# A change to a kernel

A Trainium2 kernel in raw Bass. Each change is traced through the code before it is run; then its result is given, and at the end why.

## The inputs

From the reference program:

~~~python
kernel_name = 'mk_early_fusion_d2_tok_img768_r4_ed4753'
~~~

The reference program's inputs, by name, type and shape:

~~~text
x: float32 [2, 32, 128, 128]
txt: float32 [2, 32, 192]
L0_tok_conv_w: float32 [128, 32, 8, 8]
L0_tok_conv_b: float32 [128]
L0_tok_ln1_g: float32 [2, 128]
L0_tok_ln1_b: float32 [2, 128]
L0_tok_qkv_w: float32 [2, 128, 1536]
L0_tok_out_w: float32 [2, 512, 128]
L0_tok_out_b: float32 [2, 128]
L0_tok_ln2_g: float32 [2, 128]
L0_tok_ln2_b: float32 [2, 128]
L0_tok_ff1_w: float32 [2, 128, 512]
L0_tok_ff1_b: float32 [2, 512]
L0_tok_ff2_w: float32 [2, 512, 128]
L0_tok_ff2_b: float32 [2, 128]
L0_tok_lnf_g: float32 [128]
L0_tok_lnf_b: float32 [128]
L0_tok_head_w: float32 [128, 192]
L0_tok_head_b: float32 [192]
L0_attn_w_qkv: float32 [576, 192]
L0_attn_w_proj: float32 [192, 192]
L0_attn_b_proj: float32 [192]
L0_ffn_norm_w: float32 [192]
L0_ffn_router_w: float32 [8, 192]
L0_ffn_gate_w: float32 [8, 384, 192]
L0_ffn_up_w: float32 [8, 384, 192]
L0_ffn_down_w: float32 [8, 192, 384]
L1_attn_ln1_g: float32 [8, 192]
L1_attn_ln1_b: float32 [8, 192]
L1_attn_qw: float32 [8, 12, 16, 16]
L1_attn_qb: float32 [8, 12, 16]
L1_attn_kw: float32 [8, 12, 16, 16]
L1_attn_kb: float32 [8, 12, 16]
L1_attn_vw: float32 [8, 12, 16, 16]
L1_attn_vb: float32 [8, 12, 16]
L1_attn_ln2_g: float32 [8, 192]
L1_attn_ln2_b: float32 [8, 192]
L1_attn_w1: float32 [8, 768, 192]
L1_attn_b1: float32 [8, 768]
L1_attn_w2: float32 [8, 192, 768]
L1_attn_b2: float32 [8, 192]
L1_ffn_gate_weight: float32 [8, 192]
L1_ffn_w1: float32 [8, 192, 768]
L1_ffn_b1: float32 [8, 768]
L1_ffn_w2: float32 [8, 768, 192]
L1_ffn_b2: float32 [8, 192]
~~~

## The kernel

This version passes the check below. Parts that the changes do not touch are left out, as marked.

~~~python
from contextlib import ExitStack
import numpy as np
import concourse.bass as bass
from concourse import mybir
F32 = mybir.dt.float32
F32R = mybir.dt.float32r
I32 = mybir.dt.int32
ALU = mybir.AluOpType
ACT = mybir.ActivationFunctionType
AX = mybir.AxisListType
B = 2
D = 192
CH = (128, 64)
TILE = 96
NT = 3
TILES = B * NT
TOK = NT * TILE
IMG = 256
TXT = TOK - IMG
DT, T_LAYERS, T_HEADS, T_DH, T_FF = 128, 2, 8, 64, 512
INNER = T_HEADS * T_DH
# ... lines 22 to 25 left out
IC = INNER // 128
# ... lines 27 to 30 left out
HALF = D // 2
# ... lines 32 to 42 left out
C_LNF = C_T + T_LAYERS * C_T_N
# ... lines 44 to 46 left out
P_N = P_BQ + 4
M_B1 = 4
M_N = M_B1 + MLPC
def build(nc, a, out, stop=99):
# ... lines 51 to 53 left out
    def sem(name):
        return ctx.enter_context(nc.semaphore(name))
    with ctx:
        bank = ctx.enter_context(nc.psum_tensor("bank", [128, 8, 512], F32))
# ... lines 58 to 61 left out
        head16 = sb("head16", [128, 128])
# ... lines 63 to 88 left out
        NORM_A = 2 * T_LAYERS + 1
# ... lines 90 to 107 left out
        def norm_stats(dve, step, src, rows, norm, rms=False):
# ... lines 109 to 115 left out
            if rms:
                step(last)
                step(nc.vector.tensor_tensor(veps[:, :], mv[:, :, 0], mv[:, :, 0], ALU.mult))
                step(nc.vector.tensor_tensor(mv[:, :, 1], mv[:, :, 1], veps[:, :], ALU.add))
                last = nc.vector.memset(mv[:, :, 0], 0.0)
            last.then_inc(var_ready, 1)
        def norm_rstd(pool, norm, eps, n_step):
            pool.wait_ge(var_ready, norm + 1)
            nc.gpsimd.tensor_tensor(veps[:, :], mv[:, :, 1], eps[:, :], ALU.add).then_inc(pool_step, 1)
            pool.wait_ge(pool_step, n_step + 1)
            nc.gpsimd.tensor_tensor(rstd[:, :], veps[:, :], minus_half[:, :], ALU.pow).then_inc(rstd_ready, 1)
        def norm_apply(dve, src, dst, rows, norm):
            dve.wait_ge(rstd_ready, norm + 1)
            for i in range(TILES):
                r = rows[i % NT]
                nc.vector.tensor_scalar(dst(i), src(i), mv[0:r, i, 0:1], rstd[0:r, i:i + 1],
                                        ALU.subtract, ALU.mult).then_inc(normed, 1)
# ... lines 133 to 143 left out
        def turned_out(dve, tokens, chunks, base, gain=None, shift=None, first=4):
            for b in range(B):
                for c in range(chunks):
# ... lines 147 to 149 left out
                    if gain is None:
                        ins = nc.vector.tensor_copy(xT[0:n, c, b, 0:tokens], src)
                    elif shift is None:
                        ins = nc.vector.tensor_scalar(xT[0:n, c, b, 0:tokens], src, gain(c), None, ALU.mult)
                    else:
                        ins = nc.vector.tensor_scalar(xT[0:n, c, b, 0:tokens], src, gain(c), shift(c),
                                                      ALU.mult, ALU.add)
# ... lines 157 to 164 left out
        p_cols = sb("p_cols", [128, P_N])
# ... lines 166 to 168 left out
        l_qkv_w = sb("l_qkv_w", [128, 2, 3 * HALF])
# ... lines 170 to 175 left out
        T_TILES = T_LAYERS * TILES
# ... lines 177 to 181 left out
        t_qkv_w = tb("t_qkv_w", [128, T_LAYERS, 3 * INNER])
        t_out_w = tb("t_out_w", [128, T_LAYERS, IC, DT])
        t_ff1_w = tb("t_ff1_w", [128, T_LAYERS, T_FF])
        t_ff2_w = tb("t_ff2_w", [128, T_LAYERS, FC, DT])
        t_head_w = tb("t_head_w", [128, D])
        t_rows = tb("t_rows", [TILE, T_LAYERS * 2 * DT + D])
# ... lines 188 to 192 left out
        tkT = tb("tkT", [128, IC, B, IMG])
        tqT = tb("tqT", [128, IC, B, IMG])
        tctx = tb("tctx", [128, B, IC, 128])
        tq_max = tb("tq_max", [TILE, TILES, T_HEADS])
        tq_sum = tb("tq_sum", [TILE, TILES, T_HEADS])
        tk_max = tb("tk_max", [128, IC, B])
        tk_sum = tb("tk_sum", [128, IC, B])
        tk_rec = tb("tk_rec", [128, IC, B])
# ... lines 201 to 220 left out
        tctx_done = sem("tctx_done")
        tctx_ready = sem("tctx_ready")
        tatt_done = sem("tatt_done")
# ... lines 224 to 231 left out
        def tokenizer_sync(sp):
# ... lines 233 to 238 left out
            sp.dma_start(t_rows[:, :], a["t_rows"].to_broadcast([TILE, T_LAYERS * 2 * DT + D])).then_inc(t_w_in[1], 16)
# ... lines 240 to 244 left out
        def tokenizer_tensor(pe):
# ... lines 246 to 259 left out
            for l in range(T_LAYERS):
                turn(pe, xn, T_ROWS, 1, normed, 2 * l * TILES)
                pe.wait_ge(t_w_in[0], 16)
                for which, signal in ((0, tq_done), (2, tv_done)):
                    for i in range(TILES):
                        b, j = divmod(i, NT)
                        if i == 0 and which == 0:
                            pe.wait_ge(xT_ready, turn_base(2 * l, 0) + B)
                        if which == 0 and i >= 4:
                            pe.wait_ge(tq_maxed, l * TILES + i - 3)
                        if which == 2:
# ... lines 271 to 274 left out
                        nc.tensor.matmul(bank[0:T_ROWS[j], i % 4, :], xT[:, 0, b, j * TILE:j * TILE + T_ROWS[j]],
                                         t_qkv_w[:, l, which * INNER:(which + 1) * INNER],
                                         start=True, stop=True).then_inc(signal, 1)
                for c in range(IC):
# ... lines 279 to 281 left out
                for i in range(TILES):
# ... lines 283 to 288 left out
                    for c in range(IC):
                        if j == 0:
                            pe.wait_ge(tk_exp, (l * B + b) * IC + c + 1)
# ... lines 292 to 294 left out
                for c in range(IC):
                    if c == 0:
                        pe.wait_ge(tk_exp, (l + 1) * B * IC)
# ... lines 298 to 305 left out
                for b in range(B):
                    for c in range(IC):
                        if b == 1:
                            pe.wait_ge(tctx_ready, l * B * IC + c + 1)
# ... lines 310 to 314 left out
                        last.then_inc(tctx_done, 1)
                for c in range(IC):
                    pe.wait_ge(tqT_ready, l * IC + c + 1)
                    pe.wait_ge(tctx_ready, l * B * IC + IC + c + 1)
# ... lines 319 to 321 left out
                    last.then_inc(tatt_done, 1)
                pe.wait_ge(t_w_in[1], 32)
                for i in range(TILES):
                    b, j = divmod(i, NT)
                    r = T_ROWS[j]
                    if i == 0:
                        pe.wait_ge(tatt_ready, (l + 1) * IC)
                    if i >= 4:
                        pe.wait_ge(x_attn, l * TILES + i - 3)
                    for c in range(IC):
                        last = nc.tensor.matmul(bank[0:r, i % 4, 0:DT], tqT[:, c, b, j * TILE:j * TILE + r],
                                                t_out_w[:, l, c, :], start=(c == 0), stop=(c == IC - 1))
# ... lines 334 to 351 left out
            turn(pe, xn, T_ROWS, 1, normed, 2 * T_LAYERS * TILES)
            pe.wait_ge(xT_ready, turn_base(2 * T_LAYERS, 0) + B)
# ... lines 354 to 360 left out
        def tokenizer_scalar(act):
# ... lines 362 to 365 left out
            for l in range(T_LAYERS):
# ... lines 367 to 370 left out
                for i in range(TILES):
                    act.wait_ge(tv_done, l * TILES + i + 1)
                    nc.scalar.activation(tok_tile(tv, i), bank[0:T_ROWS[i % NT], i % 4, :], ACT.Copy).then_inc(tv_copied, 1)
                for b in range(B):
                    for c in range(IC):
                        act.wait_ge(tk_maxed, l * IC + c + 1)
# ... lines 377 to 379 left out
                for i in range(TILES):
                    act.wait_ge(tk_turned, l * TILES + i + 1)
                    nc.scalar.activation(tok_tile(tk, i), bank[0:T_ROWS[i % NT], i % 4, :], ACT.Copy).then_inc(tk_ready, 1)
                for c in range(IC):
                    act.wait_ge(tq_turned, l * IC + c + 1)
                    nc.scalar.activation(tqT[:, c, :, :].rearrange("p b n -> p (b n)"), bank[:, 4 + c, :],
                                         ACT.Copy).then_inc(tqT_ready, 1)
                for c in range(IC):
                    act.wait_ge(tatt_done, l * IC + c + 1)
                    nc.scalar.activation(tqT[:, c, :, :].rearrange("p b n -> p (b n)"), bank[:, 4 + c, :],
                                         ACT.Copy).then_inc(tatt_ready, 1)
# ... lines 391 to 394 left out
        def tokenizer_pool(pool):
            for n in range(2 * T_LAYERS + 1):
                norm_rstd(pool, n, eps5, n)
        def tokenizer_vector(dve):
# ... lines 399 to 408 left out
            for l in range(T_LAYERS):
# ... lines 410 to 413 left out
                for i in range(TILES):
# ... lines 415 to 418 left out
                    nc.vector.tensor_tensor(tok_tile(tq, i).rearrange("p (h d) -> p h d", h=T_HEADS), q,
                                            tq_max[0:r, i, :].unsqueeze(2).to_broadcast([r, T_HEADS, T_DH]),
                                            ALU.subtract).then_inc(tq_maxed, 1)
                for c in range(IC):
                    dve.wait_ge(tkT_done, l * IC + c + 1)
                    nc.vector.tensor_reduce(tk_max[:, c, :], bank[:, 4 + c, :].rearrange("p (b n) -> p b n", b=B),
                                            AX.X, ALU.max, negate=True).then_inc(tk_maxed, 1)
                for i in range(TILES):
# ... lines 427 to 429 left out
                    step(nc.vector.tensor_reduce(tq_max[0:r, i, :], q, AX.X, ALU.add))
                    step(nc.vector.reciprocal(tq_sum[0:r, i, :], tq_max[0:r, i, :]))
                    nc.vector.tensor_tensor(q, q, tq_sum[0:r, i, :].unsqueeze(2).to_broadcast([r, T_HEADS, T_DH]),
                                            ALU.mult).then_inc(tq_norm, 1)
                dve.wait_ge(tk_exp, (l + 1) * B * IC)
                step(nc.vector.reciprocal(tk_rec[:, :, :], tk_sum[:, :, :]))
                for b in range(B):
                    for c in range(IC):
                        dve.wait_ge(tctx_done, (l * B + b) * IC + c + 1)
                        nc.vector.scalar_tensor_tensor(tctx[:, b, c, :], bank[:, c, 0:128], tk_rec[:, c, b:b + 1],
                                                       head64[:, :], ALU.mult, ALU.mult).then_inc(tctx_ready, 1)
                rb = l * 2 * DT
                for i in range(TILES):
                    r = T_ROWS[i % NT]
                    last = nc.vector.tensor_tensor(tok_tile(X, i), tok_tile(X, i), t_rows[0:r, rb:rb + DT], ALU.add)
                step(last)
                for i in range(TILES):
                    r = T_ROWS[i % NT]
                    dve.wait_ge(tproj_done, l * TILES + i + 1)
                    last = nc.vector.tensor_tensor(tok_tile(X, i), tok_tile(X, i), bank[0:r, i % 4, 0:DT], ALU.add)
# ... lines 450 to 455 left out
                for i in range(TILES):
                    r = T_ROWS[i % NT]
                    last = nc.vector.tensor_tensor(tok_tile(X, i), tok_tile(X, i), t_rows[0:r, rb + DT:rb + 2 * DT], ALU.add)
                step(last)
                for i in range(TILES):
                    r = T_ROWS[i % NT]
                    dve.wait_ge(tff2_done, l * TILES + i + 1)
                    nc.vector.tensor_tensor(tok_tile(X, i), tok_tile(X, i), bank[0:r, 6 + i % 2, 0:DT],
                                            ALU.add).then_inc(x_ready, 1)
                dve.wait_ge(x_ready, (l + 1) * TILES)
            norm_stats(dve, step, lambda i: tok_tile(X, i), T_ROWS, 2 * T_LAYERS)
            norm_apply(dve, lambda i: tok_tile(X, i), lambda i: xn[0:T_ROWS[i % NT], i, 0:DT], T_ROWS, 2 * T_LAYERS)
            turned_out(dve, IMG, 1, turn_base(2 * T_LAYERS, 0), lambda c: cols[:, C_LNF:C_LNF + 1],
                       lambda c: cols[:, C_LNF + 1:C_LNF + 2])
            for i in range(TILES):
                r = T_ROWS[i % NT]
                dve.wait_ge(tff2_done, T_TILES + i + 1)
                nc.vector.tensor_tensor(H[0:r, i, :], bank[0:r, i % 4, 0:D], t_rows[0:r, T_LAYERS * 2 * DT:], ALU.add).then_inc(x_ready, 1)
# ... lines 474 to 501 left out
        xB_parts = lb("xB_parts", [128, B, TOK], F32R)
        hid_parts = lb("hid_parts", [128, MLPC, B, TOK], F32R)
        layer_tensors = ExitStack()
        def rb(name, shape, dt=F32):
            return layer_tensors.enter_context(nc.sbuf_tensor(name, shape, dt))
# ... lines 507 to 512 stand in the diff
        shift_rows = rb("shift_rows", [HEADS // 2, 2, TOK], F32R)
        probs = rb("probs", [128, 4, 2, TOK])
        v_ext = rb("v_ext", [128, TILES, HEADS, 32])
        hidT = rb("hidT", [128, MLPC, TOK])
        oT = rb("oT", [128, 2, TOK])
        o_rec = rb("o_rec", [TILE, NT, 4])
        o_tmp = rb("o_tmp", [TILE, NT, 4, DH])
        layer_tensors.close()
        a_in = sem("a_in")
# ... lines 522 to 530 stand in the diff
            sp.dma_start(a_w[0:64, 1, :], a["a_w"][128:D]).then_inc(a_in, 16)
            sp.dma_start(a_proj_w[:, 0, :], a["a_proj_w"][0:128]).then_inc(a_in, 16)
            sp.dma_start(a_proj_w[0:64, 1, :], a["a_proj_w"][128:D]).then_inc(a_in, 16)
            sp.dma_start(a_row[:, :], a["a_row"].to_broadcast([TILE, D])).then_inc(a_in, 16)
        def two_chunks(out_ap, lhs, rhs):
# ... lines 536 to 538 left out
        def attn_tensor(pe):
# ... lines 540 to 552 left out
                two_chunks(bank[0:TILE, 4 + i % 4, 0:2 * D], lambda c: xT[:, c, b, j * TILE:(j + 1) * TILE],
                           lambda c: a_w[:, c, D:3 * D]).then_inc(tv_done, 1)
            for b in range(B):
                for m in range(2):
                    n = CH[m]
# ... lines 558 to 564 stand in the diff
                        nc.tensor.matmul(bank[0:n, m, 0:n], a_kv[:, i, m * 128:m * 128 + n],
                                         a_kv[:, i, D + m * 128:D + m * 128 + n], start=(j == 0), stop=(j == NT - 1))
# ... lines 567 to 581 stand in the diff
                if i >= 4:
                    pe.wait_ge(x_attn, T_TILES + i - 3)
                two_chunks(bank[0:TILE, i % 4, 0:D], lambda c: a_attT[0:CH[c], c, b, j * TILE:(j + 1) * TILE],
                           lambda c: a_proj_w[0:CH[c], c, :]).then_inc(tproj_done, 1)
        def attn_scalar(act):
            for m in range(2):
                act.wait_ge(a_q_done, m + 1)
                nc.scalar.activation(a_qT[0:CH[m], m, :, :], bank[0:CH[m], 2 * m:2 * m + 2, 0:TOK],
                                     ACT.Copy).then_inc(a_qT_ready, 1)
            for i in range(TILES):
                act.wait_ge(tv_done, T_TILES + i + 1)
# ... lines 593 to 599 stand in the diff
            def step(ins):
                linked(dve, ins)
            dve.wait_ge(txt_in, 16 * B)
            dve.wait_ge(x_ready, T_TILES + TILES)
            norm_stats(dve, step, lambda i: H[:, i, :], full, NORM_A)
# ... lines 605 to 607 left out
            step(nc.vector.tensor_tensor(H[:, :, :], H[:, :, :], a_row[:, :].unsqueeze(1).to_broadcast([TILE, TILES, D]), ALU.add))
            for i in range(TILES):
                dve.wait_ge(tv_copied, T_TILES + i + 1)
                nc.vector.scalar_tensor_tensor(a_kabs[:, i, :], a_kv[:, i, 0:D], -1.0, a_kv[:, i, 0:D],
                                               ALU.mult, ALU.max).then_inc(a_kabs_ready, 1)
            for m in range(2):
                n = CH[m]
                dve.wait_ge(a_qT_ready, m + 1)
                nc.vector.tensor_reduce(a_qsum[0:n, m, :], a_qT[0:n, m, :, :], AX.X, ALU.add, apply_absolute_value=True)
# ... lines 617 to 623 stand in the diff
                    step(nc.vector.reciprocal(a_qsum[0:n, m, b:b + 1], a_qsum[0:n, m, b:b + 1]))
# ... lines 625 to 631 stand in the diff
            dve.wait_ge(x_attn, T_TILES + TILES)
        router_in = sem("router_in")
        gate_up_in = sem("gate_up_in")
        down_in = sem("down_in")
        router_done = sem("router_done")
# ... lines 637 to 687 left out
        def input_high(act, norms):
            for b in range(B):
                for c in range(2):
                    act.wait_ge(xT_ready, turn_base(TURN_A, norms) + 2 * b + c + 1)
                    nc.scalar.activation(xB_parts[:, b, :] if c else xA_parts[:, 0, b, :], xT[:, c, b, :], ACT.Copy).then_inc(x_hi, 1)
        def input_low(dve, base):
            for b in range(B):
                dve.wait_ge(x_hi, base + 2 * b + 1)
                nc.vector.tensor_tensor(xA_parts[:, 1, b, :], xT[:, 0, b, :], xA_parts[:, 0, b, :].bitcast(F32),
                                        ALU.subtract).then_inc(x_lo, 1)
                dve.wait_ge(x_hi, base + 2 * b + 2)
                nc.vector.tensor_tensor(xB_parts[64:128, b, :], xT[64:128, 1, b, :], xB_parts[64:128, b, :].bitcast(F32),
                                        ALU.subtract).then_inc(x_lo, 1)
# ... lines 701 to 739 left out
        def mix_scalar(act):
            def weights_high(e, down):
                if down:
                    act.wait_ge(down_in, e * 16 + 16)
                    nc.scalar.activation(down_parts[:, 0, :, :], down_w[:, :, :], ACT.Copy).then_inc(w_hi, 1)
                else:
                    act.wait_ge(gate_up_in, e * 48 + 48)
                    nc.scalar.activation(gate_up_parts[:, 0, :, :], gate_up_w[:, :, :], ACT.Copy).then_inc(w_hi, 1)
            def high(e, k):
                m, b = MIDS[k]
                act.wait_ge(mid_ready, e * len(MIDS) + k + 1)
                nc.scalar.activation(hid_parts[:, m, b, :], siluT[:, m % 2, b, :], ACT.Copy).then_inc(mid_hi, 1)
# ... lines 752 to 778 left out
        def softmax8(dve, step, logits, mixture, shape):
            step(nc.vector.tensor_reduce(m_one[:, :], logits, AX.X, ALU.max))
            nc.vector.tensor_tensor(m_work[:, :, :], logits, m_one[:, :].unsqueeze(2).to_broadcast(shape),
                                    ALU.subtract).then_inc(exp8_in, 1)
            dve.wait_ge(exp8_done, mixture)
            step(nc.vector.tensor_reduce(m_one[:, :], m_work[:, :, :], AX.X, ALU.add))
            step(nc.vector.reciprocal(m_two[:, :], m_one[:, :]))
            step(nc.vector.tensor_tensor(m_p[:, :, :], m_work[:, :, :], m_two[:, :].unsqueeze(2).to_broadcast(shape), ALU.mult))
        def mix_vector(dve):
# ... lines 788 to 790 left out
            def weights_low(e, down, quarter=None):
# ... lines 792 to 795 left out
                last = nc.vector.tensor_tensor(parts[:, 1, c, n], raw[:, c, n], parts[:, 0, c, n].bitcast(F32), ALU.subtract)
                if down or quarter == 3:
                    last.then_inc(w_lo, 1)
            def low(e, k):
                m, b = MIDS[k]
                dve.wait_ge(mid_hi, e * len(MIDS) + k + 1)
                nc.vector.tensor_tensor(hid_parts[:, F1C + m, b, :], siluT[:, m % 2, b, :], hid_parts[:, m, b, :].bitcast(F32),
                                        ALU.subtract).then_inc(mid_lo, 1)
            def run(e, last):
                for k, (m, b) in enumerate(MIDS):
# ... lines 806 to 808 left out
                    nc.vector.tensor_tensor(siluT[:, m % 2, b, :], siluT[:, m % 2, b, :], bank[:, s + b.start:s + b.stop, 0:TOK],
                                            ALU.mult).then_inc(mid_ready, 1)
# ... lines 811 to 814 left out
                for i in range(TILES):
                    dve.wait_ge(down_done, e * TILES + i + 1)
                    nc.vector.scalar_tensor_tensor(H[:, i, :], bank[0:TILE, 6 + i % 2, 0:D],
                                                   m_prob[:, bass.ds(e, 1), i:i + 1].rearrange("p e i -> p (e i)")
                                                   if not last else m_prob[:, e, i:i + 1], H[:, i, :],
                                                   ALU.mult, ALU.add).then_inc(m_added, 1)
# ... lines 821 to 829 left out
            for b in range(B):
                for c in range(2):
                    dve.wait_ge(turned, turn_base(TURN_A, 1) + 2 * b + c + 1)
                    nc.vector.tensor_scalar(xT[:, c, b, :], bank[:, 4 + 2 * b + c, 0:TOK], cols[:, C_NORMW + c:C_NORMW + c + 1],
                                            None, ALU.mult).then_inc(xT_ready, 1)
# ... lines 835 to 838 left out
            step(nc.vector.tensor_tensor(H[:, :, :], H[:, :, :], m_in[:, :, :], ALU.add))
# ... lines 840 to 842 left out
            def best(src, dst):
# ... lines 844 to 846 left out
                step(nc.vector.tensor_tensor(m_work[:, :, :], m_work[:, :, :], rank, ALU.mult))
# ... lines 848 to 851 left out
            step(nc.vector.scalar_tensor_tensor(m_rest[:, :, :], m_pick[:, :, :], -2.0, m_p[:, :, :], ALU.mult, ALU.add))
            best(m_rest, m_rest)
            step(nc.vector.tensor_tensor(m_pick[:, :, :], m_pick[:, :, :], m_rest[:, :, :], ALU.add))
            step(nc.vector.tensor_tensor(m_prob[:, :, :].rearrange("p e i -> p i e"), m_p[:, :, :], m_pick[:, :, :], ALU.mult))
# ... lines 856 to 859 left out
        def pair(name):
            return [sem(f"{name}{b}") for b in range(B)]
        l_qkv_in = sem("l_qkv_in")
# ... lines 863 to 865 left out
        w2_in = sem("w2_in")
        presets = sem("presets")
        layer_link = sem("layer_link")
        l_var = pair("l_var")
        l_eps = pair("l_eps")
# ... lines 871 to 877 stand in the diff
        lo_ready = pair("lo_ready")
        q_cleared = pair("q_cleared")
        stacked = pair("stacked")
        v_done = pair("v_done")
        v_ready = pair("v_ready")
        row_scores = pair("row_scores")
        row_taken = pair("row_taken")
        shift_turned = pair("shift_turned")
        shift_copied = pair("shift_copied")
        shift_in = [[sem(f"shift_in{b}{c}") for c in range(2)] for b in range(B)]
        scores_done = pair("scores_done")
        probs_ready = pair("probs_ready")
        pv_done = pair("pv_done")
        o_copied = pair("o_copied")
        o_turned = pair("o_turned")
        o_added = pair("o_added")
        up_done1 = pair("up_done1")
        gelu_ready = pair("gelu_ready")
        down_done1 = pair("down_done1")
        r_biased = pair("r_biased")
        r_ready = pair("r_ready")
        h_layers = sem("h_layers")
        ROWS = NT * GROUPS
        QK_UNITS = 4
        PARTS = 3
# ... lines 903 to 915 stand in the diff
            def values(self, b, n, j): pass
            def row(self, b, n, u): pass
            def shift(self, b, n, c): pass
            def scores(self, b, n, k): pass
            def exps(self, b, n, k): pass
            def weigh(self, b, n, k): pass
            def collect(self, b, n, o): pass
            def turn_back(self, b, n, o): pass
            def merge(self, b, n, o): pass
            def up(self, b, n, m): pass
            def down(self, b, n, k): pass
            def load_project(self, n): pass
            def load_mlp(self, n): pass
# ... lines 929 to 935 stand in the diff
            for c in range(2):
                s.stack(b, n, c)
            for j in range(NT):
                s.values(b, n, j)
        def mlp(s, b, n):
# ... lines 941 to 949 left out
        def half(s, b, n, mlp_of, project_of):
            o = 1 - b
            for u in range(ROWS):
# ... lines 953 to 955 left out
                if mlp_of is not None:
# ... lines 957 to 970 left out
            if mlp_of is not None:
                for k in range(ROWS - DOWN_AT, DOWNS):
                    s.down(o, mlp_of, k)
            if project_of is not None:
                s.norm(o, project_of, 0)
            s.scores(b, n, 0)
            for k in range(STEPS):
                if k + 1 < STEPS:
                    s.scores(b, n, k + 1)
                s.exps(b, n, k)
                if k >= NT and k % NT == 0:
                    s.turn_back(b, n, k // NT - 1)
# ... lines 983 to 999 stand in the diff
                if k % NT == NT - 1:
                    s.collect(b, n, k // NT)
        def begin(s):
            project(s, 0, 0)
            half(s, 0, 0, None, 0)
# ... lines 1005 to 1020 left out
        def load_qkv(sp, n):
            sp.dma_start(l_qkv_w[0:HALF, :, :].rearrange("p c n -> p (c n)"), one("qkv", n)).then_inc(l_qkv_in, 16)
        def load_project_vectors(sp, n):
            sp.dma_start(p_cols[:, :], one("p_cols", n)).then_inc(l_pvec_in, 16)
# ... lines 1025 to 1034 left out
        def layers_sync_loop(sp):
            class Sync(Steps):
                def stack(self, b, n, c):
                    if c == 0:
                        sp.wait_ge(q_cleared[b], n + 1)
                    sp.wait_ge(lo_ready[b], n * QK_UNITS + 2 * c + 2)
                    picks = (slice(0, 3, 2), slice(0, 4, 3), slice(1, 3))
                    for part, pick in enumerate(picks):
                        heads = slice(c * HEADS // 2, (c + 1) * HEADS // 2)
                        sp.dma_start(qk_stack[DH * part:DH * (part + 1), b, heads, :, :].bitcast(F32),
                                     qk_parts[:, c, pick, :].bitcast(F32)).then_inc(stacked[b], 16)
# ... lines 1046 to 1079 left out
        def layers_tensor(pe):
            class Tensor(Steps):
                def turn(self, b, n, second):
                    chunks = CH if second else (HALF, HALF)
                    for j in range(NT):
                        pe.wait_ge(l_normed[b], (2 * n + second) * NT + j + 1)
                        for c in range(2):
                            last = nc.tensor.transpose(bank[0:chunks[c], SIDE + c, j * TILE:(j + 1) * TILE],
                                                       xn[:, b * NT + j, c * chunks[0]:c * chunks[0] + chunks[c]],
                                                       ident[0:TILE, 0:TILE])
                            if j == NT - 1:
# ... lines 1091 to 1103 stand in the diff
                    else:
                        pe.wait_ge(v_ready[b], n * NT + j - 1)
                    for c in range(2):
                        last = nc.tensor.matmul(bank[0:TILE, SIDE + j % 2, c * HALF:(c + 1) * HALF],
                                                pT[:, c, j * TILE:(j + 1) * TILE], l_qkv_w[:, c, 2 * HALF:3 * HALF],
                                                start=True, stop=True)
                    last.then_inc(v_done[b], 1)
# ... lines 1111 to 1164 left out
                def up(self, b, n, m):
# ... lines 1166 to 1170 left out
                    two_chunks(bank[:, SIDE + m % 2, 0:TOK], lambda c: w1[:, c, m * 128:(m + 1) * 128],
                               lambda c: xT[:, c, b, :]).then_inc(up_done1[b], 1)
                def down(self, b, n, k):
# ... lines 1174 to 1179 left out
                    for c in range(second * MLPC // 2, (second + 1) * MLPC // 2):
                        last = nc.tensor.matmul(bank[0:TILE, SIDE + j % 2, 0:D], hidT[:, c, j * TILE:(j + 1) * TILE], w2[:, c, :],
# ... lines 1182 to 1185 left out
            pe.wait_ge(presets, 4)
# ... lines 1187 to 1190 left out
        def layers_scalar(act):
            class Scalar(Steps):
                def turn(self, b, n, second):
                    if second:
                        act.wait_ge(l_mvec_in, n * 32 + 32)
                        for c in range(2):
                            r = CH[c]
# ... lines 1198 to 1203 stand in the diff
                    nc.scalar.activation(qk_parts[:, c, 2 * which, :], bank[0:HALF, SIDE + which, 0:TOK], ACT.Identity,
                                         bias=p_cols[0:HALF, P_BQ + u:P_BQ + u + 1]).then_inc(hi_ready[b], 1)
                def shift(self, b, n, c):
                    act.wait_ge(shift_turned[b], 2 * n + c + 1)
                    nc.scalar.activation(shift_rows[:, c, :], bank[0:HEADS // 2, 5, 0:TOK], ACT.Copy).then_inc(shift_copied[b], 1)
# ... lines 1209 to 1214 left out
                                             scale=float(DH) ** -0.5).then_inc(probs_ready[b], 1)
                def up(self, b, n, m):
                    if m == 0:
                        act.wait_ge(l_mvec_in, n * 32 + 32)
                    act.wait_ge(up_done1[b], n * MLPC + m + 1)
# ... lines 1220 to 1225 stand in the diff
            end(s)
        def layers_pool(pool):
            class Pool(Steps):
                def norm(self, b, n, second):
                    t = slice(b * NT, (b + 1) * NT)
                    k = 2 * n + second + 1
                    pool.wait_ge(l_var[b], k)
                    nc.gpsimd.tensor_tensor(veps[:, t], mv[:, t, 1], eps5[:, t], ALU.add).then_inc(l_eps[b], 1)
                    pool.wait_ge(l_eps[b], k)
                    nc.gpsimd.tensor_tensor(rstd[:, t], veps[:, t], minus_half[:, t], ALU.pow).then_inc(l_rstd[b], 1)
                def turn(self, b, n, second):
                    if second:
# ... lines 1238 to 1240 left out
                        nc.gpsimd.tensor_tensor(t, t, m_row[:, :].unsqueeze(1).to_broadcast([TILE, NT, D]),
                                                ALU.add).then_inc(r_biased[b], 1)
                def query(self, b, n, u):
                    if u == 0:
                        pool.wait_ge(l_turned[b], 4 * n + 2)
                        nc.gpsimd.tensor_tensor(pool_carrier[:, :], eps5[0:1, 0:1], eps5[0:1, 0:1], ALU.add)
                        nc.gpsimd.memset(qk_stack[32:STACK, b, :, 0, :].bitcast(F32), 0.0).then_inc(q_cleared[b], 1)
            nc.gpsimd.memset(v_ext[:, :, :, DH + 1:32], 0.0)
            nc.gpsimd.memset(v_ext[:, :, :, DH:DH + 1], 1.0)
            nc.gpsimd.memset(qk_stack[:, :, :, 0, :].bitcast(F32), 0.0).then_inc(presets, 1)
            pool.wait_ge(presets, 1)
            nc.gpsimd.memset(qk_stack[32:64, :, :, 1, :].bitcast(F32), 1.0).then_inc(presets, 1)
            pool.wait_ge(presets, 2)
            nc.gpsimd.memset(qk_stack[64:128, :, :, 1, :].bitcast(F32), 0.0).then_inc(presets, 1)
# ... lines 1255 to 1260 stand in the diff
            norm_rstd(pool, NORM_R, eps5, NORM_R)
            s = Pool()
            begin(s)
            with pool.Fori(0, LAYERS - 1) as n:
                body(s, n)
            end(s)
        def layers_vector(dve):
            class Vector(Steps):
# ... lines 1269 to 1276 left out
                def apply(self, b, n, second):
                    dve.wait_ge(l_rstd[b], 2 * n + second + 1)
                    for i in range(b * NT, (b + 1) * NT):
                        nc.vector.tensor_scalar(xn[:, i, :], R[:, i, :], mv[:, i, 0:1], rstd[:, i:i + 1],
                                                ALU.subtract, ALU.mult).then_inc(l_normed[b], 1)
                def turn(self, b, n, second):
                    if not second:
                        dve.wait_ge(l_pvec_in, n * 32 + 32)
# ... lines 1285 to 1291 stand in the diff
                    hi, lo = 2 * which, 2 * which + 1
                    nc.vector.scalar_tensor_tensor(qk_parts[:, c, lo, :], bank[0:HALF, SIDE + which, 0:TOK],
                                                   p_cols[0:HALF, P_BQ + u:P_BQ + u + 1], qk_parts[:, c, hi, :].bitcast(F32),
                                                   ALU.add, ALU.subtract).then_inc(lo_ready[b], 1)
                def values(self, b, n, j):
                    dve.wait_ge(v_done[b], n * NT + j + 1)
                    nc.vector.tensor_tensor(v_ext[0:TILE, b * NT + j, :, 0:DH],
                                            bank[0:TILE, SIDE + j % 2, 0:D].rearrange("p (h d) -> p h d", d=DH),
                                            p_row[:, :].rearrange("p (h d) -> p h d", d=DH), ALU.add).then_inc(v_ready[b], 1)
# ... lines 1301 to 1308 left out
                def merge(self, b, n, o):
# ... lines 1310 to 1312 left out
                    self.step(nc.vector.tensor_tensor(o_tmp[:, :, :, :], src[:, :, :, 0:DH],
                                                      o_rec[:, :, :].unsqueeze(3).to_broadcast([TILE, NT, 4, DH]), ALU.mult))
                    dst = R[:, b * NT:(b + 1) * NT, o * 64:(o + 1) * 64].rearrange("p j (h d) -> p j h d", d=DH)
                    nc.vector.tensor_tensor(dst, dst, o_tmp[:, :, :, :], ALU.add).then_inc(o_added[b], 1)
                    if o == QUADS - 1:
                        dve.wait_ge(o_added[b], n * QUADS + QUADS)
                def down(self, b, n, k):
# ... lines 1320 to 1325 left out
                    nc.vector.tensor_tensor(R[:, b * NT + j, :], R[:, b * NT + j, :], bank[0:TILE, SIDE + j % 2, 0:D],
                                            ALU.add).then_inc(r_ready[b], 1)
# ... lines 1328 to 1344 left out
            nc.vector.tensor_tensor(H[:, :, :], H[:, :, :], R[:, :, :], ALU.add).then_inc(h_layers, 1)
# ... lines 1346 to 1395 left out
        def mix2_tensor(pe):
# ... lines 1397 to 1422 left out
            with pe.Fori(0, E2) as e:
# ... lines 1424 to 1433 left out
                for i in range(TILES):
                    b, j = divmod(i, NT)
                    tokens = slice(j * TILE, (j + 1) * TILE)
                    for c in range(H2C):
# ... lines 1438 to 1443 left out
                        for x, w in ((hid_parts, 0), (hid_parts, 1), (hid2_low, 0)):
                            last = nc.tensor.matmul(bank[0:TILE, TILE_BANKS[i], 0:D], x[:, c, b, tokens], down2_parts[:, w, c, :],
                                                    start=(c == 0 and x is hid_parts and w == 0),
                                                    stop=(c == H2C - 1 and x is hid2_low))
                    last.then_inc(down2_done, 1)
        def mix2_scalar(act):
            def weights_high(e, down):
                if down:
                    act.wait_ge(w2_in, (e + LAYERS) * 16 + 16)
                    nc.scalar.activation(down2_parts[:, 0, :, :], w2[:, :, :], ACT.Copy).then_inc(w_hi, 1)
                else:
                    act.wait_ge(w1_in, e * 48 + LAYERS * 32 + 48)
                    nc.scalar.activation(up2_parts[:, 0, :, :], w1[:, :, :], ACT.Copy).then_inc(w_hi, 1)
            def high(e, k):
# ... lines 1458 to 1461 left out
                nc.scalar.activation(hid_parts[:, m, b, :], mid2[:, m % RING2, b, :], ACT.Copy).then_inc(hid2_hi, 1)
# ... lines 1463 to 1491 left out
        def mix2_vector(dve):
# ... lines 1493 to 1495 left out
            def weights_low(e, down, quarter=None):
# ... lines 1497 to 1501 left out
                last = nc.vector.tensor_tensor(parts[:, 1, c, n], raw[:, c, n], parts[:, 0, c, n].bitcast(F32), ALU.subtract)
                if down or quarter == 3:
                    last.then_inc(w_lo, 1)
            def add(e, i, gate):
                dve.wait_ge(down2_done, e * TILES + i + 1)
                nc.vector.scalar_tensor_tensor(H[:, i, :], bank[0:TILE, TILE_BANKS[i], 0:D], gate, H[:, i, :],
                                               ALU.mult, ALU.add).then_inc(y_added, 1)
            def run(e, last):
# ... lines 1510 to 1512 left out
                for k, (m, b) in enumerate(HIDS):
# ... lines 1514 to 1519 left out
                    nc.vector.tensor_tensor(hid2_low[:, m, b, :], mid2[:, m % RING2, b, :], hid_parts[:, m, b, :].bitcast(F32),
                                            ALU.subtract).then_inc(hid2_lo, 1)
                for i in range(TILES):
                    gate = s_gate[:, e, i:i + 1] if last else s_gate[:, bass.ds(e, 1), i:i + 1].rearrange("p e i -> p (e i)")
                    add(e + 1, i, gate)
# ... lines 1525 to 1545 left out
            for t in range(DIGITS):
# ... lines 1547 to 1550 left out
                nc.vector.tensor_reduce(s_count[:, :], s_reach[:, :, :], AX.X, ALU.add).then_inc(tries_counted, 1)
                dve.wait_ge(tries_total, t + 1)
                step(nc.vector.scalar_tensor_tensor(s_ok[:, :], bank[0:TILE, 1, 0:TRIES], float(PICKED), s_try[:, :],
                                                    ALU.is_ge, ALU.mult))
                step(nc.vector.tensor_reduce(s_least[:, :], s_ok[:, :], AX.X, ALU.max))
            nc.vector.tensor_scalar(above, score, s_least[:, 0:1], None, ALU.is_gt, ALU.add,
# ... lines 1557 to 1559 left out
            step(nc.vector.tensor_scalar(s_ok[:, 0:1], bank[0:TILE, 1, 0:1], -1.0, float(PICKED), ALU.mult, ALU.add))
# ... lines 1561 to 1563 left out
            step(nc.vector.tensor_tensor_scan(rank, gate, s_zero[:, :], 0.0, ALU.add, ALU.add))
            step(nc.vector.tensor_tensor(rank, rank, gate, ALU.subtract))
            step(nc.vector.tensor_tensor(rank, rank, bank[0:TILE, 2, 0:E2 * TILES], ALU.add))
            step(nc.vector.scalar_tensor_tensor(rank, rank, s_ok[:, 0:1], markf, ALU.is_lt, ALU.mult))
            step(nc.vector.tensor_tensor(rank, rank, above, ALU.add))
            nc.vector.tensor_tensor(gate, rank, score, ALU.mult).then_inc(gate_ready, 1)
            dve.wait_ge(gate_turned, 1)
            nc.vector.tensor_copy(s_gateT[:, :, :], bank[0:E2, 0:2, 0:TOK]).then_inc(gateT_ready, 1)
            for i in range(TILES):
                add(0, i, ones[0:TILE, 0:1])
# ... lines 1574 to 1579 left out
        def dbg(sp):
            for q, v in ((txt_in, 32), (g_in, 80), (router_in, 32), (gate_up_in, 48), (down_in, 16), (a_in, 80), (l_qkv_in, 16), (l_pvec_in, 32), (l_mvec_in, 32), (w1_in, 32), (w2_in, 16)):
# ... lines 1582 to 1603 left out
        def _(pool):
# ... lines 1605 to 1615 left out
            nc.gpsimd.memset(head16[:, :], 1.0).then_inc(pool_const, 1)
# ... lines 1617 to 1622 left out
            for mask, width in ((head64, T_DH), (head16, DH)):
# ... lines 1624 to 1678 left out
def layout(x):
# ... lines 1680 to 1688 left out
    p["t_out_w"] = f("L0_tok_out_w").reshape(T_LAYERS, IC, 128, DT).transpose(2, 0, 1, 3)
    p["t_ff1_w"] = f("L0_tok_ff1_w").transpose(1, 0, 2)
    p["t_ff2_w"] = f("L0_tok_ff2_w").reshape(T_LAYERS, FC, 128, DT).transpose(2, 0, 1, 3)
    p["t_head_w"] = f("L0_tok_head_w")
    p["t_rows"] = np.concatenate([v for l in range(T_LAYERS) for v in (f("L0_tok_out_b")[l], f("L0_tok_ff2_b")[l])]
# ... lines 1694 to 1696 left out
    for l in range(T_LAYERS):
# ... lines 1698 to 1710 left out
    blocks = np.zeros((LAYERS, HALF, 2, 3, HALF), np.float32)
    for h in range(HEADS):
        c, g = divmod(h, GROUPS)
        for which, n in enumerate("qkv"):
            to = slice(DH * g, DH * (g + 1)) if n == "v" else slice(g, None, GROUPS)
            blocks[:, DH * g:DH * (g + 1), c, which, to] = f(f"L1_attn_{n}w")[:, h].transpose(0, 2, 1)
    p["qkv"] = blocks.reshape(LAYERS, HALF, -1)
    half = lambda v: [col(v[k:k + HALF]) for k in range(0, v.size, HALF)]
    apart = lambda l: [col(f(f"L1_attn_{n}b")[l, GROUPS * c:GROUPS * (c + 1)].T.reshape(-1)) for c in range(2) for n in "qk"]
    per_layer = lambda of: np.stack([np.concatenate(of(l), 1) for l in range(LAYERS)])
    p["p_cols"] = per_layer(lambda l: half(f("L1_attn_ln1_g")[l]) + half(f("L1_attn_ln1_b")[l]) + apart(l))
# ... lines 1722 to 1743 left out
~~~

## The check

Each version is built for the chip and then run in the instruction-level simulator with its race detector on. The run must end, and the outputs must be finite and agree with the reference within bounds. A version can fail by a data race, a semaphore race, a deadlock, NaN or inf, wrong values, a read of memory that it has not written, or a refusal by the build. The simulator fills memory that was never written with NaN and refuses most reads of bytes that still belong to an earlier tile.

## Change 1, to the kernel above

~~~diff
--- before.py
+++ after.py
@@ -507,6 +507,8 @@
         R = rb("R", [TILE, TILES, D])
         ident_r = rb("ident_r", [TILE, TILE], F32R)
         pT = rb("pT", [128, 2, TOK])
+        pT_parts = rb("pT_parts", [128, 2, 2, TOK], F32R)
+        qk_w_parts = rb("qk_w_parts", [128, 2, 2, 2 * HALF], F32R)
         qk_parts = rb("qk_parts", [HALF, 2, 4, TOK], F32R)
         qk_stack = rb("qk_stack", [128, B, HEADS, 2, TOK], F32R)
         minus_max = rb("minus_max", [TILE, NT, HEADS], F32R)
@@ -522,9 +524,6 @@
         a_q_done = sem("a_q_done")
         a_qT_ready = sem("a_qT_ready")
         a_kabs_ready = sem("a_kabs_ready")
-        a_ctx_done = sem("a_ctx_done")
-        a_ctx_ready = sem("a_ctx_ready")
-        a_att_done = sem("a_att_done")
         a_att_ready = sem("a_att_ready")
         def attn_sync(sp):
             sp.dma_start(a_w[:, 0, :], a["a_w"][0:128]).then_inc(a_in, 16)
@@ -558,7 +557,7 @@
                     if b == 0:
                         pe.wait_ge(a_qT_ready, m + 1)
                     else:
-                        pe.wait_ge(a_ctx_ready, m + 1)
+                        pe.wait_ge(tctx_ready, T_LAYERS * B * IC + m + 1)
                     pe.wait_ge(a_kabs_ready, (b + 1) * NT)
                     for j in range(NT):
                         i = b * NT + j
@@ -567,15 +566,15 @@
                     for j in range(NT):
                         last = nc.tensor.matmul(bank[0:n, m, 256:257], a_kabs[:, b * NT + j, m * 128:m * 128 + n],
                                                 ones[0:TILE, 0:1], start=(j == 0), stop=(j == NT - 1))
-                    last.then_inc(a_ctx_done, 1)
+                    last.then_inc(tctx_done, 1)
             for b in range(B):
                 for m in range(2):
                     n = CH[m]
                     if b == 0 and m == 0:
                         pe.wait_ge(tv_copied, T_TILES + TILES)
-                    pe.wait_ge(a_ctx_ready, b * 2 + m + 1)
+                    pe.wait_ge(tctx_ready, T_LAYERS * B * IC + b * 2 + m + 1)
                     nc.tensor.matmul(bank[0:n, 4 + b * 2 + m, 0:TOK], a_ctx[0:n, b, m, 0:n], a_qT[0:n, m, b, :],
-                                     start=True, stop=True).then_inc(a_att_done, 1)
+                                     start=True, stop=True).then_inc(tatt_done, 1)
             for i in range(TILES):
                 b, j = divmod(i, NT)
                 pe.wait_ge(a_att_ready, 2 * (b + 1))
@@ -593,7 +592,7 @@
                 nc.scalar.activation(a_kv[:, i, :], bank[0:TILE, 4 + i % 4, 0:2 * D], ACT.Copy).then_inc(tv_copied, 1)
             for b in range(B):
                 for m in range(2):
-                    act.wait_ge(a_att_done, b * 2 + m + 1)
+                    act.wait_ge(tatt_done, T_LAYERS * IC + b * 2 + m + 1)
                     nc.scalar.activation(a_attT[0:CH[m], m, b, :], bank[0:CH[m], 4 + b * 2 + m, 0:TOK],
                                          ACT.Copy).then_inc(a_att_ready, 1)
         def attn_vector(dve):
@@ -617,7 +616,7 @@
             for b in range(B):
                 for m in range(2):
                     n = CH[m]
-                    dve.wait_ge(a_ctx_done, b * 2 + m + 1)
+                    dve.wait_ge(tctx_done, T_LAYERS * B * IC + b * 2 + m + 1)
                     step(nc.vector.tensor_scalar(a_ksum[0:n, b, m:m + 1], bank[0:n, m, 256:257], 1e-12, None, ALU.max))
                     step(nc.vector.tensor_scalar(a_qsum[0:n, m, b:b + 1], a_qsum[0:n, m, b:b + 1], 1e-12, None, ALU.max))
                     step(nc.vector.reciprocal(a_ksum[0:n, b, m:m + 1], a_ksum[0:n, b, m:m + 1]))
@@ -625,7 +624,7 @@
                     step(nc.vector.tensor_tensor(a_rec[0:n, b, m:m + 1], a_ksum[0:n, b, m:m + 1],
                                                  a_qsum[0:n, m, b:b + 1], ALU.mult))
                     nc.vector.scalar_tensor_tensor(a_ctx[0:n, b, m, 0:n], bank[0:n, m, 0:n], a_rec[0:n, b, m:m + 1],
-                                                   head16[0:n, 0:n], ALU.mult, ALU.mult).then_inc(a_ctx_ready, 1)
+                                                   head16[0:n, 0:n], ALU.mult, ALU.mult).then_inc(tctx_ready, 1)
             for i in range(TILES):
                 dve.wait_ge(tproj_done, T_TILES + i + 1)
                 nc.vector.tensor_tensor(H[:, i, :], H[:, i, :], bank[0:TILE, i % 4, 0:D], ALU.add).then_inc(x_attn, 1)
@@ -871,7 +870,9 @@
         l_rstd = pair("l_rstd")
         l_normed = pair("l_normed")
         l_turned = pair("l_turned")
-        pT_ready = pair("pT_ready")
+        p_high = pair("p_high")
+        p_ready = pair("p_ready")
+        P_HIGH, P_READY, P_WEIGHTS = (3, 2), (5, 4), (1, 0)
         xT_up = pair("xT_up")
         qk_done = pair("qk_done")
         hi_ready = pair("hi_ready")
@@ -903,13 +904,15 @@
         STEPS = QUADS * NT
         UNITS = 2 * STEPS
         MERGE_AT, APPLY_AT, UP_AT, FIRST_SHIFT, DOWN_AT = 0, 2, 4, 9, 13
-        QUERY_AT = 2
+        QUERY_AT = 3
         DOWNS = 2 * NT
         SIDE = 6
         class Steps:
             def norm(self, b, n, second): pass
             def apply(self, b, n, second): pass
             def turn(self, b, n, second): pass
+            def weight_parts(self, n): pass
+            def input_parts(self, b, n): pass
             def query(self, b, n, u): pass
             def split(self, b, n, u): pass
             def stack(self, b, n, c): pass
@@ -929,7 +932,10 @@
         def project(s, b, n):
             s.norm(b, n, 0)
             s.apply(b, n, 0)
+            if b == 0:
+                s.weight_parts(n)
             s.turn(b, n, 0)
+            s.input_parts(b, n)
             for u in range(QK_UNITS):
                 s.query(b, n, u)
                 s.split(b, n, u)
@@ -983,17 +989,22 @@
                 if project_of is not None:
                     if k == 0:
                         s.apply(o, project_of, 0)
-                    u = k - QUERY_AT
-                    if 1 <= u <= QK_UNITS:
-                        s.split(o, project_of, u - 1)
-                        if u % 2 == 0:
-                            s.stack(o, project_of, u // 2 - 1)
-                    if 0 <= u < QK_UNITS:
-                        s.query(o, project_of, u)
-                    if 0 <= u - QK_UNITS < NT:
-                        s.values(o, project_of, u - QK_UNITS)
+                        if o == 0:
+                            s.weight_parts(project_of)
+                    if k == QUERY_AT - 1:
+                        s.input_parts(o, project_of)
+                    if k in (QUERY_AT + 1, QUERY_AT + 2):
+                        c = k - QUERY_AT - 1
+                        for u in (2 * c, 2 * c + 1):
+                            s.split(o, project_of, u)
+                        s.stack(o, project_of, c)
+                    if k in (QUERY_AT, QUERY_AT + 1):
+                        for u in (2 * (k - QUERY_AT), 2 * (k - QUERY_AT) + 1):
+                            s.query(o, project_of, u)
+                    if QUERY_AT + 2 <= k < QUERY_AT + 2 + NT:
+                        s.values(o, project_of, k - QUERY_AT - 2)
                 s.weigh(b, n, k)
-                if project_of is not None and k == QUERY_AT - 1:
+                if project_of is not None and k == QUERY_AT - 2:
                     s.turn(o, project_of, 0)
                 if k >= NT and k % NT == 0:
                     s.merge(b, n, k // NT - 1)
@@ -1091,13 +1102,15 @@
                                 last.then_inc(l_turned[b], 1)
                 def query(self, b, n, u):
                     c, which = divmod(u, 2)
-                    if u == 0:
-                        pe.wait_ge(l_qkv_in, n * 16 + 16)
-                        pe.wait_ge(pT_ready[b], 2 * n + 2)
+                    if which == 0:
+                        pe.wait_ge(p_ready[b], P_READY[b] * n + P_WEIGHTS[b] + 3 + c)
                     if u >= 2:
                         pe.wait_ge(lo_ready[b], n * QK_UNITS + u - 1)
-                    nc.tensor.matmul(bank[0:HALF, SIDE + which, 0:TOK], l_qkv_w[:, c, which * HALF:(which + 1) * HALF],
-                                     pT[:, c, :], start=True, stop=True).then_inc(qk_done[b], 1)
+                    for w, x in ((0, 0), (0, 1), (1, 0)):
+                        last = nc.tensor.matmul(bank[0:HALF, SIDE + which, 0:TOK],
+                                                qk_w_parts[:, w, c, which * HALF:(which + 1) * HALF], pT_parts[:, x, c, :],
+                                                start=(w + x == 0), stop=(w == 1))
+                    last.then_inc(qk_done[b], 1)
                 def values(self, b, n, j):
                     if j < 2:
                         pe.wait_ge(lo_ready[b], n * QK_UNITS + QK_UNITS - 1 + j)
@@ -1198,6 +1211,13 @@
                             act.wait_ge(l_turned[b], 4 * n + 2 + c + 1)
                             nc.scalar.activation(xT[0:r, c, b, :], bank[0:r, SIDE + c, 0:TOK], ACT.Identity,
                                                  scale=m_cols[0:r, c:c + 1], bias=m_cols[0:r, 2 + c:3 + c]).then_inc(xT_up[b], 1)
+                def weight_parts(self, n):
+                    act.wait_ge(l_qkv_in, n * 16 + 16)
+                    nc.scalar.activation(qk_w_parts[:, 0, :, :], l_qkv_w[:, :, 0:2 * HALF], ACT.Copy).then_inc(p_high[0], 1)
+                def input_parts(self, b, n):
+                    for c in range(2):
+                        act.wait_ge(p_ready[b], P_READY[b] * n + P_WEIGHTS[b] + c + 1)
+                        nc.scalar.activation(pT_parts[0:HALF, 0, c, :], pT[0:HALF, c, :], ACT.Copy).then_inc(p_high[b], 1)
                 def split(self, b, n, u):
                     c, which = divmod(u, 2)
                     act.wait_ge(qk_done[b], n * QK_UNITS + u + 1)
@@ -1220,6 +1240,7 @@
                     nc.scalar.activation(hidT[:, m, :], bank[:, SIDE + m % 2, 0:TOK], ACT.Gelu,
                                          bias=m_cols[:, M_B1 + m:M_B1 + m + 1]).then_inc(gelu_ready[b], 1)
             s = Scalar()
+            act.wait_ge(presets, 4)
             begin(s)
             with act.Fori(0, LAYERS - 1) as n:
                 body(s, n)
@@ -1255,6 +1276,7 @@
             pool.wait_ge(presets, 3)
             nc.gpsimd.memset(l_qkv_w[HALF:128, :, :], 0.0)
             nc.gpsimd.memset(pT[HALF:128, :, :], 0.0)
+            nc.gpsimd.memset(pT_parts[HALF:128, :, :, :].bitcast(F32), 0.0)
             nc.gpsimd.memset(probs[TILE:128, :, :, :], 0.0)
             nc.gpsimd.memset(v_ext[TILE:128, :, :, :], 0.0).then_inc(presets, 1)
             pool.wait_ge(presets, 4)
@@ -1285,7 +1307,16 @@
                         for c in range(2):
                             dve.wait_ge(l_turned[b], 4 * n + c + 1)
                             nc.vector.tensor_scalar(pT[0:HALF, c, :], bank[0:HALF, SIDE + c, 0:TOK], p_cols[0:HALF, c:c + 1],
-                                                    p_cols[0:HALF, 2 + c:3 + c], ALU.mult, ALU.add).then_inc(pT_ready[b], 1)
+                                                    p_cols[0:HALF, 2 + c:3 + c], ALU.mult, ALU.add).then_inc(p_ready[b], 1)
+                def weight_parts(self, n):
+                    dve.wait_ge(p_high[0], P_HIGH[0] * n + 1)
+                    nc.vector.tensor_tensor(qk_w_parts[:, 1, :, :], l_qkv_w[:, :, 0:2 * HALF],
+                                            qk_w_parts[:, 0, :, :].bitcast(F32), ALU.subtract).then_inc(p_ready[0], 1)
+                def input_parts(self, b, n):
+                    for c in range(2):
+                        dve.wait_ge(p_high[b], P_HIGH[b] * n + P_WEIGHTS[b] + c + 1)
+                        nc.vector.tensor_tensor(pT_parts[0:HALF, 1, c, :], pT[0:HALF, c, :],
+                                                pT_parts[0:HALF, 0, c, :].bitcast(F32), ALU.subtract).then_inc(p_ready[b], 1)
                 def split(self, b, n, u):
                     c, which = divmod(u, 2)
                     dve.wait_ge(hi_ready[b], n * QK_UNITS + u + 1)
~~~

### Trace

**Step 1. Inventory, in diff order.**
- Two new F32R layer tensors after `pT`: `pT_parts` [128,2,2,288] and `qk_w_parts` [128,2,2,192].
- `a_ctx_done`, `a_ctx_ready` and `a_att_done` are dropped. The attention now counts on `tctx_done`, `tctx_ready`, `tatt_done` with offsets.
- `pT_ready` becomes `p_ready`. `p_high` and the tuples `P_HIGH`, `P_READY`, `P_WEIGHTS` are new.
- `QUERY_AT` goes from 2 to 3. New steps `weight_parts`, `input_parts`. `project` and `half` are reordered.
- PE `query`: three F32R matmuls into bank 6+which.
- ACT: high parts, plus a wait on `presets`. Pool: one more memset. DVE: low parts.

**Step 2. Do the shared attention counters start where the offsets say?** The tokenizer increments `tctx_done` once per (l, b, c): 2·2·4 = 16, as `T_LAYERS * B * IC` says. `tctx_ready` has the same nest, 16. `tatt_done` is per (l, c): 8, as `T_LAYERS * IC`. The attention adds 1..4 to each, and its waits ask 17..20 and 9..12. Each semaphore has one incrementing engine: PE, DVE, PE. The old waits sit at the same places with the same producers, so no edge is lost.

**Step 3. `p_ready` and `p_high` counts.** For b=0 DVE runs `weight_parts` (1), `turn` c=0,1 (2, 3), `input_parts` (4, 5), so 5 per layer. ACT waits `5n + 1 + c + 1` = 2, 3 for the two `pT` chunks. PE waits `5n + 1 + 3 + c` = 4, 5. For b=1: turn 1, 2, low 3, 4; ACT waits 1, 2 and PE 3, 4. `p_high[0]` is weight 1, inputs 2, 3; DVE waits 1, then 2, 3. `p_high[1]` is 1, 2. At n=1 for b=0 the bases are 5 and 3, matching `P_READY[0]` and `P_HIGH[0]`. Only DVE increments `p_ready`, only ACT `p_high`. In `half` the order weight (k=0), turn (k=1), input (k=2) is the same as in `project`.

**Step 4. Can the new schedule lock?** `STEPS` is 9, by the indices of o and k. With `QUERY_AT` 3: turn after `weigh` at k=1, inputs k=2, queries 0,1 at k=3, splits 0,1 with stack 0 then queries 2,3 at k=4, splits 2,3 and stack 1 at k=5, values at k=5,6,7. All fit.
- k=0: ACT passes `exps(0)`, waits `l_qkv_in`, releases DVE. The load's waits are in left-out lines; previously PE needed the load at k=2. Sync's printed per-k work is only `stack`.
- k=2: ACT waits for DVE's turn, which waits for PE transposes after `weigh(1)`, which needs `exps(1)`, already past on ACT.
- k=4: query 2 needs `lo_ready` 4n+1. DVE gives it after ACT split 0, which needs `qk_done` from k=3. `exps(4)` needs `scores(4)`, issued by PE at k=3, ahead of the queries. No cycle.

**Step 5. Banks 6 and 7.** Is bank 7 free when query 1 writes it without its own wait? Query 0 waited for the first low part, which follows both DVE turn reads of banks 6 and 7 on that queue. Its `p_ready` value 4 can only be reached after both turns' own increments. Query 2 waits `lo_ready` 4n+1, query 3 waits 4n+2; each low split waits `hi_ready`, so ACT has read too. Values j=0,1 wait 4n+3 and 4n+4; j=2 waits `v_ready` 3n+1. Matmul group: (0,0) starts, (0,1) adds, (1,0) stops, one group per bank, as the Trainium skill's PSUM page demands of a bank's first matmul.

**Step 6. Single buffers shared by both batches.** `pT_parts`: ACT overwrites it for the other batch after `p_ready`, from a DVE turn, after `l_turned`, a PE transpose issued after the old queries. The TensorE page states that matmuls start and complete in program order, so those reads are over. DVE's old read of the high half precedes its new turn increment. `pT`: ACT's read is covered by DVE's wait on `p_high` before the next turn.
`qk_w_parts` for layer n+1: may batch 1's queries of layer n still read it? ACT already ran `split(1, n, 3)`, which waits `qk_done[1]` to 4n+4, so the last query has completed. DVE's low write follows ACT's `p_high`.
`l_qkv_w`: its new readers are ACT and DVE, both finished before `p_ready`, hence before PE's queries and values of that layer. The reload's own guard is unseen.

**Step 7. Unwritten bytes.** `l_qkv_w` has DMA data in rows 0:96 and zeros in 96:128 from Pool. ACT reads all 128 rows, and `act.wait_ge(presets, 4)` orders that memset first. `pT_parts[HALF:128]` is zeroed for all x and c before the fourth preset, and PE waits `presets` 4. Rows 0:96 of high and low are written per c before the matching query wait. `qk_w_parts` gets all 128 rows in both halves. Could the fourth preset count before the `pT_parts` memset ends? Each Q7 core finishes its share of one instruction before the next, and completion takes all eight cores.

**Step 8. Removed wait on `l_qkv_in` in PE.** `values` still reads `l_qkv_w` directly. The load reaches PE through ACT's wait, `p_high[0]`, DVE, `p_ready`. For b=1 DVE's queue has the b=0 weight step earlier in that layer. The edge holds.

**Step 9. `qk_parts`, stack and Pool.** ACT's split writes `qk_parts` with no wait on `stacked`. Batch 1's split needs `qk_done[1]`, a PE result after the earlier rows and scores that consume batch 0's stack; the stack wait itself is left out. The doubled grouping keeps stack c after units 2c and 2c+1, and Sync waits `lo_ready` 2c+2.

**Step 10. Legality, values and space.** Shapes match: `l_qkv_w[:, :, 0:2*HALF]` is [128,2,192]. The high copy, `.bitcast(F32)` subtract and bitcast memset have the form of the file's other parts. DVE's two SBUF inputs both start at partition 0. The dropped low·low product is tiny; weight columns keep q then k. The growth is 4608 + 3072 = 7680 bytes per partition; the total cannot be formed. The later layer tensors move by that much over memory shared with hidden phases. ACT's new presets wait places its first new write after Pool's presets, whose own guard is not printed.

**Step 11. Weighing.** No printed line gives a fault. The riskiest new access is ACT overwriting `qk_w_parts` while PE may read it for batch 1; `act.wait_ge(qk_done[b], n * QK_UNITS + u + 1)` closes it. What remains is SBUF space and the hidden load guard. A pass is expected.

Verdict before the run: it passes the check (chance of passing: 84 in 100).

### Result

The version passed the check.

## Why change 1 passed

A near version failed with a data race:

~~~text
RaceCondition: Single-core race (core 0)
READ(l_qkv_w) without proper synchronization with prior op WRITE(l_qkv_w) which is Pool instruction #47, but this READ is only synchronized with Pool instructions through #41.
Prior Instruction I-368 :  PL Memset wait:S[presets]>=3 out=[dt.float32@l_qkv_w_set+55296:[[576, 32], [1, 576]]] mode=Const constant=0 
Current Instruction I-3034 : ACT Activation wait:S[l_qkv_in]>=16 out=[dt.float32r@qk_w_parts_set:[[768, 128], [1, 384]]] in=[dt.float32@l_qkv_w_set:[[576, 128], [288, 2], [1, 192]], 0, 1, 0] func=ActivationFunctionType.Copy  update:S[p_high0]++1
~~~

From that version to this one:

~~~diff
--- before.py
+++ after.py
@@ -1241,4 +1241,5 @@
                                          bias=m_cols[:, M_B1 + m:M_B1 + m + 1]).then_inc(gelu_ready[b], 1)
             s = Scalar()
+            act.wait_ge(presets, 4)
             begin(s)
             with act.Fori(0, LAYERS - 1) as n:
~~~

The easiest place to break was a new reader of `l_qkv_w`. ACT's `weight_parts` copies all 128 rows of `l_qkv_w[:, :, 0:2 * HALF]`. The DMA that raises `l_qkv_in` fills only `l_qkv_w[0:HALF, :, :]`, 96 rows. Rows 96 to 127 come from Pool's `nc.gpsimd.memset(l_qkv_w[HALF:128, :, :], 0.0)`. So `act.wait_ge(l_qkv_in, n * 16 + 16)` orders only the first part.

The near version lacks just `act.wait_ge(presets, 4)`. Its message names I-368, the memset at offset 55296 = 96 × 576, against I-3034, the 128-row copy into `qk_w_parts`, which waits on `l_qkv_in` alone. The copy was ordered only behind Pool #41, while the memset is #47. Before the change only PE read these rows, behind `pe.wait_ge(presets, 4)`; the high copy moved the first read to ACT.

Here the wait stands ahead of `begin(s)`. The fourth preset rides on the `v_ext[TILE:128, ...]` memset, issued after the `l_qkv_w` one. Both start at partition 96, so the same Q7 cores serve both in order. DVE's read inherits the order through `p_high`.

The deciding rule, from the message and the code: a read needs its engine to be ordered, by a wait or an explicit drain, after every earlier write of the bytes it reads.

The trace in hindsight. Step 7 decided it: it split `l_qkv_w` into 96 DMA rows and 32 Pool rows and named `act.wait_ge(presets, 4)`, the line whose absence makes the near version race. The counts recompute: 16, 16 and 8 for the attention offsets; 5 and 4 for `P_READY`, 3 and 2 for `P_HIGH`; 4608 + 3072 = 7680 bytes. Steps 4 and 6 leave the `l_qkv_w` reload guard unseen, step 9 leans on left-out stack waits, and step 10 could not form a space total. The pass settles those doubts for the build and the simulator's race detector; nothing was run on a chip.

To carry over. When a change moves the first read of a tile to another engine, list every writer of the rows read, padding memsets included, and find that engine's wait for each; here `l_qkv_in` covered only the rows the DMA filled.
